# A change to a kernel

A Trainium2 kernel in raw Bass. Each change is traced through the code before it is run; then its result is given, and at the end why.

## The inputs

From the reference program:

~~~python
kernel_name = 'mk_seq_preln_d1_jaxref_r4_b929b8'
~~~

The reference program's inputs, by name, type and shape:

~~~text
L0_attn_x: float32 [4, 2048, 256]
L0_attn_W_in: float32 [1024, 256]
L0_attn_conv_w: float32 [512, 1, 4]
L0_attn_conv_b: float32 [512]
L0_attn_W_x: float32 [33, 512]
L0_attn_W_dt: float32 [512, 1]
L0_attn_b_dt: float32 [512]
L0_attn_A_log: float32 [16]
L0_attn_D: float32 [512]
L0_attn_W_out: float32 [256, 512]
L0_ffn_w1_w: float32 [1024, 256]
L0_ffn_w1_s: float32 [1024]
L0_ffn_w2_w: float32 [1024, 256]
L0_ffn_w2_s: float32 [1024]
L0_ffn_h1_w: float32 [1024, 1024]
L0_ffn_h1_s: float32 [1024]
L0_ffn_h2_w: float32 [1024, 1024]
L0_ffn_h2_s: float32 [1024]
L0_ffn_w3_w: float32 [256, 1024]
L0_ffn_w3_s: float32 [256]
~~~

## The kernel

This version passes the check below. Parts that the changes do not touch are left out, as marked.

~~~python
from contextlib import ExitStack
import concourse.bass as bass
from concourse import mybir
F32 = mybir.dt.float32
ALU = mybir.AluOpType
ACT = mybir.ActivationFunctionType
P = 128
EPS = 1e-5
LOW = -40.0
HIGH = 40.0
T = 256
NT = T // P
TB = 512
NTB = TB // P
def program(nc, x, w_in, conv_w, conv_b, w_x, w_dt, b_dt, a_log, d_skip, w_out,
            w1, s1, w2, s2, h1, t1, h2, t2, w3, s3, x1_dram, out):
    BATCH, SEQ, DIM = x.shape
    DI = w_out.shape[0]
    TAPS = conv_w.shape[-1]
    NS = a_log.shape[0]
    HID = w1.shape[1]
    KD, ET, KH = DIM // P, DI // P, HID // P
    CHUNKS = BATCH * SEQ // T
    PER_SEQ = SEQ // T
    CB = BATCH * SEQ // TB
    HALO = TAPS - 1
    ROW_B, ROW_C, ROW_DT = 0, 32, 64
    assert DIM == 2 * P and DI == 4 * P and NT == 2 and NS % 2 == 0 and CHUNKS % 2 == 0 and CHUNKS >= 4
    x_rows = x.rearrange("b (c n p) d -> p (b c) n d", p=P, n=NT)
    x1_rows = x1_dram.rearrange("b (c n p) d -> p (b c) n d", p=P, n=NT)
    x1_rows_b = x1_dram.rearrange("b (c n p) d -> p (b c) n d", p=P, n=NTB)
    out_rows = out.rearrange("b (c n p) d -> p (b c) n d", p=P, n=NTB)
    with ExitStack() as ctx:
        def sb(name, shape, dt=F32, where=ctx):
            return where.enter_context(nc.sbuf_tensor(name, shape, dt))
        def sem(name):
            return ctx.enter_context(nc.semaphore(name))
        ident = sb("ident", [P, P])
        eps = sb("eps", [P, 1])
        w1_sb = sb("w1_sb", [P, KD, HID])
        w2_sb = sb("w2_sb", [P, KD, HID])
        h1_sb = sb("h1_sb", [P, KH, HID])
        h2_sb = sb("h2_sb", [P, KH, HID])
        w3_sb = sb("w3_sb", [P, KH, DIM])
        scales = sb("scales", [P, 4, KH])
        s3_row = sb("s3_row", [P, DIM])
        a_only = ctx.enter_context(ExitStack())
# ... lines 48 to 81 left out
        gsig = sb("gsig", [P, NT, DI], where=a_only)
        g = sb("g", [P, NT, DI], where=a_only)
        gT = gsig[:].rearrange("p n d -> p (n d)").rearrange("p (e t) -> p e t", t=T)
        x_res = sb("x_res", [P, 2, NT, DIM], where=a_only)
        x1_sb = sb("x1_sb", [P, 2, NT, DIM], where=a_only)
        a_only.close()
        xb = sb("xb", [P, 2, NTB, DIM])
        bn_b = sb("bn_b", [P, NTB, 6])
        mv_b = sb("mv_b", [P, NTB, 2])
        log_var_b = sb("log_var_b", [P, NTB])
        rstd_b = sb("rstd_b", [P, NTB])
        xn_b = sb("xn_b", [P, NTB, DIM])
        xnT_b = sb("xnT_b", [P, KD, TB])
        silu_b = sb("silu_b", [P, 2, TB])
        act1 = sb("act1", [P, KH, TB])
        act2 = sb("act2", [P, KH, TB])
        prod_b = sb("prod_b", [P, NTB, DIM])
        out_sb = sb("out_sb", [P, 2, NTB, DIM])
        banks = ctx.enter_context(nc.psum_tensor("banks", [P, 8, 512], F32))
        decay = [banks[:, 2 * s:2 * s + 2, :].rearrange("p b t -> p (b t)").rearrange("p (e t) -> p e t", t=T) for s in range(2)]
        turned = [banks[:, 4 + n, :] for n in range(NT)]
        front_bank = banks[:, 6, :]
        post_bank = banks[:, 7, :]
        ring = [banks[:, n, :] for n in range(6)]
        weights_in = sem("weights_in")
        mlp_weights_in = sem("mlp_weights_in")
# ... lines 108 to 140 left out
        def after(eng, s, value):
            if not (isinstance(value, int) and value <= 0):
                eng.wait_ge(s, value)
        FJ = 10
        F_XN, F_XP, F_CONV, F_SSM, F_C, F_DT, F_ACC = 0, 1, 3, 5, 6, 7, 8
        PE_FRONT = {2: 0, 3: 1, 4: 2, 5: 3, 6: 4, 9: 5, 10: 6, 11: 7, 12: 8, 14: 9}
        PE_POST = {5: 0, 7: 1, 9: 2}
        PJ = 3
        PAIRS = NS // 2
        def front_job(c, k):
            return FJ * c + k
# ... lines 152 to 159 left out
        LONG, SHORT = PAIRS + PJ, PAIRS
        def post_bank_base(c):
            return 2 if isinstance(c, int) and c == 0 else 2 + SHORT + LONG * (c - 1)
        def post_bank_job(c, job):
            first, last = (isinstance(c, int) and c == n for n in (0, CHUNKS - 1))
            return post_bank_base(c) + post_bank_order(not first, not last)[job]
        def pair_job(c, k):
            if k >= 2:
                return post_bank_job(c, ("b", k))
            if isinstance(c, int) and c == 0:
                return k
            return post_bank_job(c - 1, ("b", PAIRS + k))
        def post_job(c, j):
            if isinstance(c, int) and c == CHUNKS - 1:
                return post_bank_base(c) + LONG - 2 + j
            return post_bank_job(c + 1, ("p", j))
        def bodies(front, scan, post, start, eng):
            def body(c, par, has_front, has_post):
                def between(n):
                    if has_post:
                        post(c - 1, 1 - par, n)
                    if has_front:
                        front(c + 1, 1 - par, n)
                scan(c, par, between, has_front)
            for n in range(NS):
                front(0, 0, n)
            start()
            body(0, 0, True, False)
            body(1, 1, True, True)
            with eng.Fori(1, CHUNKS // 2 - 1) as pair:
                body(2 * pair, 0, True, True)
                body(2 * pair + 1, 1, True, True)
            body(CHUNKS - 2, 0, True, True)
            body(CHUNKS - 1, 1, False, True)
            for n in range(NS):
                post(CHUNKS - 1, 1, n)
# ... lines 196 to 202 left out
        RING = 6
        J_L1, J_H1 = 0, 2 * KH
        J_T = J_H1 + KH
        J_H2 = J_T + KD
        J_OUT = J_H2 + KH
        BJOBS = J_OUT + NTB // 2
# ... lines 209 to 211 left out
        stats_b_ready = sem("stats_b_ready")
        logvar_b_done = sem("logvar_b_done")
        rstd_b_ready = sem("rstd_b_ready")
        xn_b_ready = sem("xn_b_ready")
        ring_full = sem("ring_full")
        ring_taken = [sem(f"ring_taken{n}") for n in range(RING)]
        xnT_b_ready = sem("xnT_b_ready")
        silu_b_ready = sem("silu_b_ready")
        gated_ready = sem("gated_ready")
        hidden1_ready = sem("hidden1_ready")
        hidden2_ready = sem("hidden2_ready")
        prod_ready = sem("prod_ready")
        out_ready = sem("out_ready")
        out_stored = sem("out_stored")
        def ring_job(c, k):
            if isinstance(c, int) and c == CB - 1 and k >= J_H2:
                k -= KD
            return (KD + k) % RING, KD + BJOBS * c + k, BJOBS // RING * c + (KD + k) // RING
        def turn_job(c, d):
            return (d % RING, d, 0) if isinstance(c, int) and c == 0 else ring_job(c - 1, J_T + d)
        def bodies_b(eng, body):
            body(0, 0, True)
            body(1, 1, True)
            with eng.Fori(1, CB // 2 - 1) as pair:
                body(2 * pair, 0, True)
                body(2 * pair + 1, 1, True)
            body(CB - 2, 0, True)
            body(CB - 1, 1, False)
        block = ctx.enter_context(nc.Block())
        @block.sync
        def _(sp):
            sp.dma_start(w_in_sb[:], w_in.rearrange("(k p) n -> p k n", p=P)).then_inc(weights_in, 16)
            sp.dma_start(conv_w_sb[:], conv_w.rearrange("(e p) o k -> p e (o k)", p=P)).then_inc(weights_in, 16)
            for dst, src in ((conv_b_sb, conv_b), (w_dt_sb, w_dt), (b_dt_sb, b_dt), (d_sb, d_skip)):
# ... lines 246 to 254 left out
            def both(first, first_value, second, second_value):
                values = [v if isinstance(v, int) else sp.snap(v) for v in (first_value, second_value)]
                sp.wait_ge(setup, 6)
                after(sp, first, values[0])
                after(sp, second, values[1])
            def load_x(c, par):
                both(xn_ready, c - 1, x_in, 16 * c)
                sp.dma_start(x_sb[:, par:par + 1], x_rows[:, bass.ds(c, 1)]).then_inc(x_in, 16)
            def load_res(c, par):
                both(x1_ready, c - 1, xres_in, 16 * c)
                sp.dma_start(x_res[:, par:par + 1], x_rows[:, bass.ds(c, 1)]).then_inc(xres_in, 16)
            def store_x1(c, par):
                both(x1_ready, c + 1, x1_out, 16 * c)
                sp.dma_start(x1_rows[:, bass.ds(c, 1)], x1_sb[:, par:par + 1]).then_inc(x1_out, 16)
            load_x(0, 0)
            load_x(1, 1)
            load_res(0, 0)
            load_res(1, 1)
            for dst, src in ((w1_sb, w1), (w2_sb, w2), (h1_sb, h1), (h2_sb, h2), (w3_sb, w3)):
                sp.dma_start(dst[:], src.rearrange("(k p) n -> p k n", p=P)).then_inc(mlp_weights_in, 16)
            for k, s in enumerate((s1, s2, t1, t2)):
                sp.dma_start(scales[:, k], s).then_inc(mlp_weights_in, 16)
            sp.dma_start(s3_row[:], s3.rearrange("(o n) -> o n", o=1).to_broadcast([P, DIM])).then_inc(mlp_weights_in, 16)
            load_x(2, 0)
            load_x(3, 1)
# ... lines 280 to 288 left out
            for c in (CHUNKS - 2, CHUNKS - 1):
                store_x1(c, c % 2)
            sp.wait_ge(x1_out, 16 * CHUNKS)
            sp.wait_ge(carry_ready, NS * CHUNKS)
            def load_b(c, par):
                both(out_ready, c - 1, xb_in, 16 * c)
                sp.dma_start(xb[:, par:par + 1], x1_rows_b[:, bass.ds(c, 1)]).then_inc(xb_in, 16)
            def body(c, par, more):
                if more:
                    load_b(c + 1, 1 - par)
                both(out_ready, c + 1, out_stored, 16 * c)
                sp.dma_start(out_rows[:, bass.ds(c, 1)], out_sb[:, par:par + 1]).then_inc(out_stored, 16)
            load_b(0, 0)
            bodies_b(sp, body)
            sp.wait_ge(out_stored, 16 * CB)
        @block.gpsimd
        def _(pool):
            nc.gpsimd.memset(w_x_sb[:], 0.0).then_inc(setup, 1)
            nc.gpsimd.memset(ident[:], 1.0).then_inc(setup, 1)
            nc.gpsimd.memset(eps[:], EPS).then_inc(setup, 1)
            nc.gpsimd.memset(keep[:], 1.0).then_inc(setup, 1)
            nc.gpsimd.memset(carry[:], 0.0).then_inc(setup, 1)
            nc.gpsimd.memset(xp[:], 0.0).then_inc(setup, 1)
            pool.wait_ge(setup, 6)
            nc.gpsimd.affine_select(out=ident[:], in_=ident[:], compare_op=ALU.is_equal, fill=0.0, base=0,
                                    pattern=[[-1, P]], channel_multiplier=1).then_inc(setup, 1)
            nc.gpsimd.memset(keep[:, 0:CHUNKS:PER_SEQ], 0.0).then_inc(setup, 1)
            pool.wait_ge(setup, 8)
            def front(c, par, n):
                if n == NS - 1:
                    pool.wait_ge(dt_ready, c + 1)
                    nc.gpsimd.tensor_tensor(u[:, par], dt[:, par], xc[:], ALU.mult).then_inc(u_ready, 1)
            def scan(c, par, between, more):
                pool.wait_ge(u_ready, c + 1)
                pool.wait_ge(keep_ready, c + 1)
                def carry_out(n):
                    pool.wait_ge(scan_done, NS * c + n + 1)
                    nc.gpsimd.tensor_tensor(carry[:, n, :], h[:, n % 2, :, T - 1],
                                            keep_next[:, par:par + 1].to_broadcast([P, ET]), ALU.mult).then_inc(carry_ready, 1)
                for n in range(NS):
                    if n % 2 == 0:
                        pool.wait_ge(post_taken, pair_job(c, n // 2) + 1)
                    after(pool, scan_done, NS * c + n - 1)
                    nc.gpsimd.tensor_tensor(ub[:, n % 2], u[:, par],
                                            b_row[:, (n // 2) % 2, n % 2:n % 2 + 1, :].to_broadcast([P, ET, T]),
                                            ALU.mult).then_inc(ub_ready, 1)
                    if n >= 1:
                        carry_out(n - 1)
                    between(n)
                carry_out(NS - 1)
            bodies(front, scan, lambda c, par, n: None, lambda: None, pool)
        @block.scalar
        def _(act):
            nc.scalar.preload_act_table_set("natural_log_exp_and_others")
            act.wait_ge(weights_in, 16 * 11)
            nc.scalar.activation(neg_a[:], neg_a[:], ACT.Exp).then_inc(a_ready, 1)
            act.wait_ge(diag_ready, 1)
            act.wait_ge(setup, 8)
            def after_setup(s, value):
                value = value if isinstance(value, int) else act.snap(value)
                act.wait_ge(setup, 8)
                after(act, s, value)
            def take_front(c, k, dst, src):
                act.wait_ge(front_full, front_job(c, k) + 1)
                nc.scalar.activation(dst, src, ACT.Copy).then_inc(front_taken, 1)
            def take_acc(c, par, q):
                after(act, gm_ready, c - 1)
                take_front(c, F_ACC + q, acc[:, par, q], front_bank)
# ... lines 357 to 392 left out
            def post(c, par, n):
                if n == 3:
                    sigmoid(gsig[:], g[:], gm_ready, c + 1, gate_step, 3 * c, act)
                if n in (7, 9):
                    j = (n - 7) // 2
                    act.wait_ge(post_full, post_job(c, j) + 1)
                    nc.scalar.activation(gT[:, 2 * j:2 * j + 2], post_bank.rearrange("p (e t) -> p e t", e=2), ACT.Copy).then_inc(post_taken, 1)
            def scan(c, par, between, more):
                act.wait_ge(dt_ready, c + 1)
                after_setup(carry_ready, NS * (c - 1))
                nc.scalar.activation(keep_next[:, par:par + 1], keep[:, bass.ds(c + 1, 1)], ACT.Copy).then_inc(keep_ready, 1)
                for n in range(NS):
                    if n % 2 == 1:
                        take_pair(c, (n + 1) // 2) if n < NS - 1 else None
                    after(act, scan_done, NS * c + n - 1)
                    nc.scalar.activation(decay[n % 2], dt[:, par], ACT.Exp, scale=neg_a[:, n:n + 1]).then_inc(decay_ready, 1)
                    if n == 1:
                        take_acc(c, par, 1)
                    between(n)
            bodies(front, scan, post, lambda: None, act)
            act.wait_ge(mlp_weights_in, 16 * 10)
            def take(job, dst, func, scale, done):
                bank, place, of_bank = job
                act.wait_ge(ring_full, place + 1)
                nc.scalar.activation(dst, ring[bank], func, scale=scale).then_inc(ring_taken[bank], 1)
                act.wait_ge(ring_taken[bank], of_bank + 1)
                act.sem_inc(done, 1)
            def rstd_of(c):
                act.wait_ge(stats_b_ready, c + 1)
                nc.scalar.activation(log_var_b[:], mv_b[:, :, 1], ACT.Ln, bias=eps[:, 0:1]).then_inc(logvar_b_done, 1)
                act.wait_ge(logvar_b_done, c + 1)
                nc.scalar.activation(rstd_b[:], log_var_b[:], ACT.Exp, scale=-0.5).then_inc(rstd_b_ready, 1)
            def turned_rows(c):
                for d in range(KD):
                    take(turn_job(c, d), xnT_b[:, d], ACT.Copy, 1.0, xnT_b_ready)
            def body(c, par, more):
                for o in range(KH):
                    after(act, gated_ready, KH * c + o - 1)
                    take(ring_job(c, J_L1 + 2 * o), silu_b[:, o % 2], ACT.Silu, scales[:, 0, o:o + 1], silu_b_ready)
                if more:
                    rstd_of(c + 1)
                for o in range(KH):
                    take(ring_job(c, J_H1 + o), act2[:, o], ACT.Gelu, scales[:, 2, o:o + 1], hidden1_ready)
                if more:
                    turned_rows(c + 1)
                for o in range(KH):
                    take(ring_job(c, J_H2 + o), act1[:, o], ACT.Gelu, scales[:, 3, o:o + 1], hidden2_ready)
            rstd_of(0)
            turned_rows(0)
            bodies_b(act, body)
        @block.vector
        def _(dve):
            dve.wait_ge(weights_in, 16 * 11)
# ... lines 446 to 507 left out
            def scan(c, par, between, more):
                def recur(n):
                    dve.wait_ge(decay_ready, NS * c + n + 1)
                    dve.wait_ge(ub_ready, NS * c + n + 1)
                    for q in range(NT):
                        after(dve, turn_full[q], NS * c + n - 1)
                    after(dve, carry_ready, NS * c + n - 1)
                    for e in range(ET):
                        last = nc.vector.tensor_tensor_scan(h[:, n % 2, e], decay[n % 2][:, e], ub[:, n % 2, e],
                                                            carry[:, n, e:e + 1], ALU.mult, ALU.add)
                    last.then_inc(scan_done, 1)
                def add_y(n):
                    for q in range(NT):
                        if n == 0:
                            dve.wait_ge(front_taken, front_job(c, F_ACC) + q + 1)
                        dve.wait_ge(turn_full[q], NS * c + n + 1)
                        after(dve, y_added[q], NS * c + n)
                        nc.vector.scalar_tensor_tensor(out=acc[:, par, q], in0=turned[q], scalar=c_tok[:, par, q, n:n + 1], in1=acc[:, par, q],
                                                       op0=ALU.mult, op1=ALU.add).then_inc(y_added[q], 1)
                recur(0)
                for n in range(NS):
                    if n + 1 < NS:
                        recur(n + 1)
                    add_y(n)
                    between(n)
            bodies(front, scan, post, lambda: None, dve)
            dve.wait_ge(mlp_weights_in, 16 * 10)
            def stats_b(c, par):
                dve.wait_ge(xb_in, 16 * (c + 1))
                for q in range(NTB):
                    last = nc.vector.bn_stats(bn_b[:, q], xb[:, par, q])
                last.then_inc(bn_b_done, 1)
                dve.wait_ge(setup, 8)
                dve.wait_ge(bn_b_done, c + 1)
                for q in range(NTB):
                    last = nc.vector.bn_aggr(mv_b[:, q], bn_b[:, q])
                last.then_inc(stats_b_ready, 1)
            def normalize_b(c, par):
                dve.wait_ge(rstd_b_ready, c + 1)
                for q in range(NTB):
                    last = nc.vector.tensor_scalar(xn_b[:, q], xb[:, par, q], mv_b[:, q, 0:1], rstd_b[:, q:q + 1],
                                                   ALU.subtract, ALU.mult)
                last.then_inc(xn_b_ready, 1)
            def body(c, par, more):
                if more:
                    stats_b(c + 1, 1 - par)
                for o in range(KH):
                    bank, place, of_bank = ring_job(c, J_L1 + 2 * o + 1)
                    dve.wait_ge(silu_b_ready, KH * c + o + 1)
                    dve.wait_ge(ring_full, place + 1)
                    nc.vector.scalar_tensor_tensor(out=act1[:, o], in0=ring[bank], scalar=scales[:, 1, o:o + 1], in1=silu_b[:, o % 2],
                                                   op0=ALU.mult, op1=ALU.mult).then_inc(ring_taken[bank], 1)
                    dve.wait_ge(ring_taken[bank], of_bank + 1)
                    dve.sem_inc(gated_ready, 1)
                if more:
                    normalize_b(c + 1, 1 - par)
                for j in range(NTB // 2):
                    bank, place, of_bank = ring_job(c, J_OUT + j)
                    dve.wait_ge(ring_full, place + 1)
                    nc.vector.tensor_tensor(prod_b[:, 2 * j:2 * j + 2], ring[bank].rearrange("p (n d) -> p n d", n=2),
                                            s3_row[:].rearrange("p (o d) -> p o d", o=1).to_broadcast([P, 2, DIM]),
                                            ALU.mult).then_inc(ring_taken[bank], 1)
                    dve.wait_ge(ring_taken[bank], of_bank + 1)
                after(dve, out_stored, 16 * (c - 1))
                nc.vector.tensor_tensor(out_sb[:, par], prod_b[:], xb[:, par], ALU.add).then_inc(out_ready, 1)
            stats_b(0, 0)
            normalize_b(0, 0)
            bodies_b(dve, body)
        @block.tensor
        def _(pe):
            pe.wait_ge(weights_in, 16 * 11)
            pe.wait_ge(setup, 8)
            pe.wait_ge(diag_ready, 1)
            def select(row):
                return ident[:, row:row + 1].to_broadcast([P, P])
            def front(c, par, n):
# ... lines 584 to 587 left out
                if job == F_XN:
                    pe.wait_ge(xn_ready, c + 1)
                    for q in range(NT):
                        for d in range(KD):
# ... lines 592 to 638 left out
            def pair_rows(c, par, k):
                after(pe, post_taken, pair_job(c, k))
                for j in range(2):
                    last = nc.tensor.matmul(post_bank[:, j * T:(j + 1) * T], select(ROW_B + 2 * k + j), ssm[:, par], start=True, stop=True)
                last.then_inc(post_full, 1)
# ... lines 644 to 658 left out
            def start():
                pair_rows(0, 0, 0)
                pair_rows(0, 0, 1)
            bodies(front, scan, post, start, pe)
            pe.wait_ge(mlp_weights_in, 16 * 10)
            def free(job):
                bank, place, of_bank = job
                after(pe, ring_taken[bank], of_bank)
                return ring[bank]
            def turn_rows(c):
                pe.wait_ge(xn_b_ready, c + 1)
                for d in range(KD):
                    bank = free(turn_job(c, d))
                    for q in range(NTB):
                        last = nc.tensor.transpose(bank[:, q * P:(q + 1) * P], xn_b[:, q, d * P:(d + 1) * P], ident[:])
                    last.then_inc(ring_full, 1)
            def layer(c, job0, weights, rows, rows_ready, count):
                first = RING // 2
                tiles = [list(range(first))] + [[o] for o in range(first, KH)]
                for group in tiles:
                    banks_of = [free(ring_job(c, job0 + o)) for o in group]
                    for k in range(KH):
                        if group[0] == 0:
                            pe.wait_ge(rows_ready, KH * c + k + 1)
                        for o, bank in zip(group, banks_of):
                            last = nc.tensor.matmul(bank, weights[:, k, o * P:(o + 1) * P], rows[:, k], start=(k == 0), stop=(k == KH - 1))
                            if k == KH - 1:
                                last.then_inc(ring_full, 1)
            def body(c, par, more):
                pe.wait_ge(xnT_b_ready, KD * (c + 1))
                for o in range(KH):
                    for i, weights in enumerate((w1_sb, w2_sb)):
                        bank = free(ring_job(c, J_L1 + 2 * o + i))
                        for d in range(KD):
                            last = nc.tensor.matmul(bank, weights[:, d, o * P:(o + 1) * P], xnT_b[:, d], start=(d == 0), stop=(d == KD - 1))
                        last.then_inc(ring_full, 1)
                layer(c, J_H1, h1_sb, act1, gated_ready, KH)
                if more:
                    turn_rows(c + 1)
                layer(c, J_H2, h2_sb, act2, hidden1_ready, KH)
                banks_of = [free(ring_job(c, J_OUT + j)) for j in range(NTB // 2)]
                for half in range(2):
                    for k in range(KH):
                        if half == 0:
                            pe.wait_ge(hidden2_ready, KH * c + k + 1)
                        for j, bank in enumerate(banks_of):
                            q = 2 * j + half
                            last = nc.tensor.matmul(bank[:, half * DIM:(half + 1) * DIM], act1[:, k, q * P:(q + 1) * P], w3_sb[:, k],
                                                    start=(k == 0), stop=(k == KH - 1))
                            if half == 1 and k == KH - 1:
                                last.then_inc(ring_full, 1)
            turn_rows(0)
            bodies_b(pe, body)
_INS = ["x", "w_in", "conv_w", "conv_b", "w_x", "w_dt", "b_dt", "a_log", "d_skip", "w_out",
        "w1", "s1", "w2", "s2", "h1", "t1", "h2", "t2", "w3", "s3"]
def kernel(**inputs):
    import numpy as np
    import concourse.bacc as bacc
    from concourse.bass_utils import run_bass_kernel_spmd
    a = {k[3:]: np.asarray(v) for k, v in inputs.items()}
    def turn(w):
        return np.ascontiguousarray(w.T)
    def columns(v):
        return np.ascontiguousarray(v.reshape(-1, P).T)
    arrays = {
        "x": a["attn_x"], "w_in": turn(a["attn_W_in"]), "conv_w": a["attn_conv_w"], "conv_b": columns(a["attn_conv_b"]),
        "w_x": turn(a["attn_W_x"]), "w_dt": columns(a["attn_W_dt"]), "b_dt": columns(a["attn_b_dt"]),
        "a_log": a["attn_A_log"], "d_skip": columns(a["attn_D"]), "w_out": turn(a["attn_W_out"]),
        "w1": turn(a["ffn_w1_w"]), "s1": columns(a["ffn_w1_s"]), "w2": turn(a["ffn_w2_w"]), "s2": columns(a["ffn_w2_s"]),
        "h1": turn(a["ffn_h1_w"]), "t1": columns(a["ffn_h1_s"]), "h2": turn(a["ffn_h2_w"]), "t2": columns(a["ffn_h2_s"]),
        "w3": turn(a["ffn_w3_w"]), "s3": a["ffn_w3_s"],
    }
    nc = bacc.Bacc("TRN2", target_bir_lowering=False, num_devices=1)
    args = [nc.dram_tensor(f"in_{k}", arrays[k].shape, mybir.dt.from_np(arrays[k].dtype), kind="ExternalInput").ap() for k in _INS]
    x1 = nc.dram_tensor("x1_scratch", arrays["x"].shape, F32, kind="Internal").ap()
    out = nc.dram_tensor("out", arrays["x"].shape, F32, kind="ExternalOutput").ap()
    program(nc, *args, x1, out)
    r = run_bass_kernel_spmd(nc, [{f"in_{k}": arrays[k] for k in _INS}], core_ids=[0])
    return r.results[0]["out"]
~~~

## The check

Each version is built for the chip and then run in the instruction-level simulator with its race detector on. The run must end, and the outputs must be finite and agree with the reference within bounds. A version can fail by a data race, a semaphore race, a deadlock, NaN or inf, wrong values, a read of memory that it has not written, or a refusal by the build. The simulator fills memory that was never written with NaN and refuses most reads of bytes that still belong to an earlier tile.

## Change 1, to the kernel above

~~~diff
--- before.py
+++ after.py
@@ -2,6 +2,8 @@
 import concourse.bass as bass
 from concourse import mybir
 F32 = mybir.dt.float32
+F32R = mybir.dt.float32r
+I32 = mybir.dt.int32
 ALU = mybir.AluOpType
 ACT = mybir.ActivationFunctionType
 P = 128
@@ -24,6 +26,9 @@
     PER_SEQ = SEQ // T
     CB = BATCH * SEQ // TB
     HALO = TAPS - 1
+    PIECE = NT * DI
+    LOW_MASK = 0xFFF
+    FLAG_STEPS = (2 * KD + 2 * KH + KH * DIM // HID) * HID // PIECE + 3
     ROW_B, ROW_C, ROW_DT = 0, 32, 64
     assert DIM == 2 * P and DI == 4 * P and NT == 2 and NS % 2 == 0 and CHUNKS % 2 == 0 and CHUNKS >= 4
     x_rows = x.rearrange("b (c n p) d -> p (b c) n d", p=P, n=NT)
@@ -37,11 +42,11 @@
             return ctx.enter_context(nc.semaphore(name))
         ident = sb("ident", [P, P])
         eps = sb("eps", [P, 1])
-        w1_sb = sb("w1_sb", [P, KD, HID])
-        w2_sb = sb("w2_sb", [P, KD, HID])
-        h1_sb = sb("h1_sb", [P, KH, HID])
-        h2_sb = sb("h2_sb", [P, KH, HID])
-        w3_sb = sb("w3_sb", [P, KH, DIM])
+        mlp_shapes = {"w1": [P, KD, HID], "w2": [P, KD, HID], "h1": [P, KH, HID], "h2": [P, KH, HID], "w3": [P, KH, DIM]}
+        with ExitStack() as as_loaded:
+            full = {name: sb(f"{name}_full", shape, where=as_loaded) for name, shape in mlp_shapes.items()}
+        rounded = {name: sb(f"{name}_rounded", shape, F32R) for name, shape in mlp_shapes.items()}
+        flag = sb("flag", [1, 1], I32)
         scales = sb("scales", [P, 4, KH])
         s3_row = sb("s3_row", [P, DIM])
         a_only = ctx.enter_context(ExitStack())
@@ -82,8 +87,12 @@
         gsig = sb("gsig", [P, NT, DI], where=a_only)
         g = sb("g", [P, NT, DI], where=a_only)
         gT = gsig[:].rearrange("p n d -> p (n d)").rearrange("p (e t) -> p e t", t=T)
+        low_bits = gsig[:].rearrange("p n d -> p (n d)").bitcast(I32)
         x_res = sb("x_res", [P, 2, NT, DIM], where=a_only)
         x1_sb = sb("x1_sb", [P, 2, NT, DIM], where=a_only)
+        low_found = sb("low_found", [P, 1], I32, where=a_only)
+        not_exact = sb("not_exact", [P, 1], where=a_only)
+        ones = sb("ones", [P, 1], where=a_only)
         a_only.close()
         xb = sb("xb", [P, 2, NTB, DIM])
         bn_b = sb("bn_b", [P, NTB, 6])
@@ -91,12 +100,16 @@
         log_var_b = sb("log_var_b", [P, NTB])
         rstd_b = sb("rstd_b", [P, NTB])
         xn_b = sb("xn_b", [P, NTB, DIM])
-        xnT_b = sb("xnT_b", [P, KD, TB])
         silu_b = sb("silu_b", [P, 2, TB])
-        act1 = sb("act1", [P, KH, TB])
-        act2 = sb("act2", [P, KH, TB])
         prod_b = sb("prod_b", [P, NTB, DIM])
         out_sb = sb("out_sb", [P, 2, NTB, DIM])
+        row_shapes = {"xnT_b": [P, KD, TB], "act1": [P, KH, TB], "act2": [P, KH, TB]}
+        with ExitStack() as whole_only:
+            whole = {name: sb(f"{name}_whole", shape, where=whole_only) for name, shape in row_shapes.items()}
+        high = {name: sb(f"{name}_high", shape, F32R) for name, shape in row_shapes.items()}
+        low = {name: sb(f"{name}_low", shape, F32R) for name, shape in row_shapes.items()}
+        WIDE = 4
+        wide = sb("wide", [P, WIDE, TB])
         banks = ctx.enter_context(nc.psum_tensor("banks", [P, 8, 512], F32))
         decay = [banks[:, 2 * s:2 * s + 2, :].rearrange("p b t -> p (b t)").rearrange("p (e t) -> p e t", t=T) for s in range(2)]
         turned = [banks[:, 4 + n, :] for n in range(NT)]
@@ -223,6 +236,35 @@
         prod_ready = sem("prod_ready")
         out_ready = sem("out_ready")
         out_stored = sem("out_stored")
+        wide_ready = sem("wide_ready")
+        high_ready = sem("high_ready")
+        rows_split = sem("rows_split")
+        flag_step = sem("flag_step")
+        count_ready = sem("count_ready")
+        flag_ready = sem("flag_ready")
+        rounded_dve = sem("rounded_dve")
+        rounded_pool = sem("rounded_pool")
+        rounded_act = sem("rounded_act")
+        S_H1, S_T, S_H2 = KH, 2 * KH, 2 * KH + KD
+        SJOBS = 3 * KH + KD
+        assert 2 * SJOBS % WIDE == 0 and (KD + SJOBS * -1 + S_T) % WIDE == 0
+        def split_job(c, k):
+            if isinstance(c, int) and c == CB - 1 and k >= S_H2:
+                k -= KD
+            return KD + SJOBS * c + k
+        def split_turn(c, d):
+            return d if isinstance(c, int) and c == 0 else split_job(c - 1, S_T + d)
+        def wide_slot(par, k):
+            return (KD + SJOBS * par + k) % WIDE
+        def wide_turn_slot(par, d):
+            return wide_slot(1 - par, S_T + d)
+        def on_flag(eng, pass_b):
+            eng.wait_ge(flag_ready, 1)
+            value = eng.value_load(flag[0:1, 0:1])
+            with eng.If(value == 0):
+                pass_b(True)
+            with eng.Else():
+                pass_b(False)
         def ring_job(c, k):
             if isinstance(c, int) and c == CB - 1 and k >= J_H2:
                 k -= KD
@@ -270,7 +312,7 @@
             load_x(1, 1)
             load_res(0, 0)
             load_res(1, 1)
-            for dst, src in ((w1_sb, w1), (w2_sb, w2), (h1_sb, h1), (h2_sb, h2), (w3_sb, w3)):
+            for dst, src in ((full["w1"], w1), (full["w2"], w2), (full["h1"], h1), (full["h2"], h2), (full["w3"], w3)):
                 sp.dma_start(dst[:], src.rearrange("(k p) n -> p k n", p=P)).then_inc(mlp_weights_in, 16)
             for k, s in enumerate((s1, s2, t1, t2)):
                 sp.dma_start(scales[:, k], s).then_inc(mlp_weights_in, 16)
@@ -298,9 +340,11 @@
                     load_b(c + 1, 1 - par)
                 both(out_ready, c + 1, out_stored, 16 * c)
                 sp.dma_start(out_rows[:, bass.ds(c, 1)], out_sb[:, par:par + 1]).then_inc(out_stored, 16)
-            load_b(0, 0)
-            bodies_b(sp, body)
-            sp.wait_ge(out_stored, 16 * CB)
+            def pass_b(exact):
+                load_b(0, 0)
+                bodies_b(sp, body)
+                sp.wait_ge(out_stored, 16 * CB)
+            on_flag(sp, pass_b)
         @block.gpsimd
         def _(pool):
             nc.gpsimd.memset(w_x_sb[:], 0.0).then_inc(setup, 1)
@@ -337,6 +381,11 @@
                     between(n)
                 carry_out(NS - 1)
             bodies(front, scan, lambda c, par, n: None, lambda: None, pool)
+            pool.wait_ge(mlp_weights_in, 16 * 10)
+            def pass_b(exact):
+                if exact:
+                    nc.gpsimd.tensor_copy(rounded["h2"][:], full["h2"][:]).then_inc(rounded_pool, 1)
+            on_flag(pool, pass_b)
         @block.scalar
         def _(act):
             nc.scalar.preload_act_table_set("natural_log_exp_and_others")
@@ -411,35 +460,63 @@
                     between(n)
             bodies(front, scan, post, lambda: None, act)
             act.wait_ge(mlp_weights_in, 16 * 10)
+            def rstd_of(c):
+                act.wait_ge(stats_b_ready, c + 1)
+                nc.scalar.activation(log_var_b[:], mv_b[:, :, 1], ACT.Ln, bias=eps[:, 0:1]).then_inc(logvar_b_done, 1)
+                act.wait_ge(logvar_b_done, c + 1)
+                nc.scalar.activation(rstd_b[:], log_var_b[:], ACT.Exp, scale=-0.5).then_inc(rstd_b_ready, 1)
             def take(job, dst, func, scale, done):
                 bank, place, of_bank = job
                 act.wait_ge(ring_full, place + 1)
                 nc.scalar.activation(dst, ring[bank], func, scale=scale).then_inc(ring_taken[bank], 1)
                 act.wait_ge(ring_taken[bank], of_bank + 1)
                 act.sem_inc(done, 1)
-            def rstd_of(c):
-                act.wait_ge(stats_b_ready, c + 1)
-                nc.scalar.activation(log_var_b[:], mv_b[:, :, 1], ACT.Ln, bias=eps[:, 0:1]).then_inc(logvar_b_done, 1)
-                act.wait_ge(logvar_b_done, c + 1)
-                nc.scalar.activation(rstd_b[:], log_var_b[:], ACT.Exp, scale=-0.5).then_inc(rstd_b_ready, 1)
-            def turned_rows(c):
+            def take_wide(job, row, slot, func, scale):
+                after(act, rows_split, row - WIDE + 1)
+                take(job, wide[:, slot], func, scale, wide_ready)
+            def turned_rows(c, par, exact):
                 for d in range(KD):
-                    take(turn_job(c, d), xnT_b[:, d], ACT.Copy, 1.0, xnT_b_ready)
-            def body(c, par, more):
-                for o in range(KH):
-                    after(act, gated_ready, KH * c + o - 1)
-                    take(ring_job(c, J_L1 + 2 * o), silu_b[:, o % 2], ACT.Silu, scales[:, 0, o:o + 1], silu_b_ready)
-                if more:
-                    rstd_of(c + 1)
-                for o in range(KH):
-                    take(ring_job(c, J_H1 + o), act2[:, o], ACT.Gelu, scales[:, 2, o:o + 1], hidden1_ready)
-                if more:
-                    turned_rows(c + 1)
-                for o in range(KH):
-                    take(ring_job(c, J_H2 + o), act1[:, o], ACT.Gelu, scales[:, 3, o:o + 1], hidden2_ready)
-            rstd_of(0)
-            turned_rows(0)
-            bodies_b(act, body)
+                    if exact:
+                        take_wide(turn_job(c, d), split_turn(c, d), wide_turn_slot(par, d), ACT.Copy, 1.0)
+                    else:
+                        take(turn_job(c, d), whole["xnT_b"][:, d], ACT.Copy, 1.0, xnT_b_ready)
+            def high_gated(c, par, o):
+                row = split_job(c, o)
+                act.wait_ge(wide_ready, row + 1)
+                nc.scalar.activation(high["act1"][:, o], wide[:, wide_slot(par, o)], ACT.Copy).then_inc(high_ready, 1)
+            def pass_b(exact):
+                def body(c, par, more):
+                    for o in range(KH):
+                        if not exact:
+                            after(act, gated_ready, KH * c + o - 1)
+                        elif o >= 2:
+                            act.wait_ge(wide_ready, split_job(c, o - 2) + 1)
+                        take(ring_job(c, J_L1 + 2 * o), silu_b[:, o % 2], ACT.Silu, scales[:, 0, o:o + 1], silu_b_ready)
+                        if exact and o >= 1:
+                            high_gated(c, par, o - 1)
+                    if exact:
+                        high_gated(c, par, KH - 1)
+                    if more:
+                        rstd_of(c + 1)
+                    for o in range(KH):
+                        if exact:
+                            take_wide(ring_job(c, J_H1 + o), split_job(c, S_H1 + o), wide_slot(par, S_H1 + o), ACT.Gelu, scales[:, 2, o:o + 1])
+                        else:
+                            take(ring_job(c, J_H1 + o), whole["act2"][:, o], ACT.Gelu, scales[:, 2, o:o + 1], hidden1_ready)
+                    if more:
+                        turned_rows(c + 1, 1 - par, exact)
+                    for o in range(KH):
+                        if exact:
+                            slot = wide_slot(par, S_H2 + o - (0 if more else KD))
+                            take_wide(ring_job(c, J_H2 + o), split_job(c, S_H2 + o), slot, ACT.Gelu, scales[:, 3, o:o + 1])
+                        else:
+                            take(ring_job(c, J_H2 + o), whole["act1"][:, o], ACT.Gelu, scales[:, 3, o:o + 1], hidden2_ready)
+                if exact:
+                    nc.scalar.activation(rounded["w3"][:], full["w3"][:], ACT.Copy).then_inc(rounded_act, 1)
+                rstd_of(0)
+                turned_rows(0, 0, exact)
+                bodies_b(act, body)
+            on_flag(act, pass_b)
         @block.vector
         def _(dve):
             dve.wait_ge(weights_in, 16 * 11)
@@ -530,7 +607,33 @@
                         recur(n + 1)
                     add_y(n)
                     between(n)
+                    if isinstance(c, int) and c == 0 and n >= 2:
+                        look_at_weights(2 * (n - 2))
+                        look_at_weights(2 * (n - 2) + 1)
+            pieces = [full[name][:].rearrange("p k n -> p (k n)")[:, at:at + PIECE].bitcast(I32)
+                      for name, shape in mlp_shapes.items() for at in range(0, shape[1] * shape[2], PIECE)]
+            assert len(pieces) + 2 <= 2 * NS - 2 and len(pieces) + 3 == FLAG_STEPS
+            def look_at_weights(step):
+                if step == 0:
+                    dve.wait_ge(mlp_weights_in, 16 * 10)
+                    nc.vector.tensor_tensor(low_bits, pieces[0], pieces[1], ALU.bitwise_or).then_inc(flag_step, 1)
+                    nc.vector.memset(ones[:], 1.0).then_inc(flag_step, 1)
+                    return
+                last_or = len(pieces) - 2
+                if step > last_or + 3:
+                    return
+                dve.wait_ge(flag_step, step + 1)
+                if step <= last_or:
+                    nc.vector.tensor_tensor(low_bits, low_bits, pieces[step + 1], ALU.bitwise_or).then_inc(flag_step, 1)
+                elif step == last_or + 1:
+                    nc.vector.tensor_scalar(low_bits, low_bits, LOW_MASK, None, ALU.bitwise_and).then_inc(flag_step, 1)
+                elif step == last_or + 2:
+                    nc.vector.tensor_reduce(low_found[:], low_bits, mybir.AxisListType.X, ALU.max).then_inc(flag_step, 1)
+                else:
+                    nc.vector.tensor_scalar(not_exact[:], low_found[:], 0.0, None, ALU.not_equal).then_inc(flag_step, 1)
             bodies(front, scan, post, lambda: None, dve)
+            dve.wait_ge(count_ready, 1)
+            nc.vector.tensor_copy(flag[:], ring[0][0:1, 0:1]).then_inc(flag_ready, 1)
             dve.wait_ge(mlp_weights_in, 16 * 10)
             def stats_b(c, par):
                 dve.wait_ge(xb_in, 16 * (c + 1))
@@ -548,31 +651,71 @@
                     last = nc.vector.tensor_scalar(xn_b[:, q], xb[:, par, q], mv_b[:, q, 0:1], rstd_b[:, q:q + 1],
                                                    ALU.subtract, ALU.mult)
                 last.then_inc(xn_b_ready, 1)
-            def body(c, par, more):
-                if more:
-                    stats_b(c + 1, 1 - par)
-                for o in range(KH):
-                    bank, place, of_bank = ring_job(c, J_L1 + 2 * o + 1)
-                    dve.wait_ge(silu_b_ready, KH * c + o + 1)
-                    dve.wait_ge(ring_full, place + 1)
-                    nc.vector.scalar_tensor_tensor(out=act1[:, o], in0=ring[bank], scalar=scales[:, 1, o:o + 1], in1=silu_b[:, o % 2],
-                                                   op0=ALU.mult, op1=ALU.mult).then_inc(ring_taken[bank], 1)
-                    dve.wait_ge(ring_taken[bank], of_bank + 1)
-                    dve.sem_inc(gated_ready, 1)
-                if more:
-                    normalize_b(c + 1, 1 - par)
-                for j in range(NTB // 2):
-                    bank, place, of_bank = ring_job(c, J_OUT + j)
-                    dve.wait_ge(ring_full, place + 1)
-                    nc.vector.tensor_tensor(prod_b[:, 2 * j:2 * j + 2], ring[bank].rearrange("p (n d) -> p n d", n=2),
-                                            s3_row[:].rearrange("p (o d) -> p o d", o=1).to_broadcast([P, 2, DIM]),
-                                            ALU.mult).then_inc(ring_taken[bank], 1)
-                    dve.wait_ge(ring_taken[bank], of_bank + 1)
-                after(dve, out_stored, 16 * (c - 1))
-                nc.vector.tensor_tensor(out_sb[:, par], prod_b[:], xb[:, par], ALU.add).then_inc(out_ready, 1)
-            stats_b(0, 0)
-            normalize_b(0, 0)
-            bodies_b(dve, body)
+            def gate(c, par, o, exact):
+                bank, place, of_bank = ring_job(c, J_L1 + 2 * o + 1)
+                dve.wait_ge(silu_b_ready, KH * c + o + 1)
+                dve.wait_ge(ring_full, place + 1)
+                if exact:
+                    row = split_job(c, o)
+                    after(dve, rows_split, row - WIDE + 1)
+                    dst = wide[:, wide_slot(par, o)]
+                else:
+                    dst = whole["act1"][:, o]
+                nc.vector.scalar_tensor_tensor(out=dst, in0=ring[bank], scalar=scales[:, 1, o:o + 1], in1=silu_b[:, o % 2],
+                                               op0=ALU.mult, op1=ALU.mult).then_inc(ring_taken[bank], 1)
+                dve.wait_ge(ring_taken[bank], of_bank + 1)
+                dve.sem_inc(wide_ready if exact else gated_ready, 1)
+            def take_high(row, slot, dst):
+                dve.wait_ge(wide_ready, row + 1)
+                nc.vector.tensor_copy(dst, wide[:, slot]).then_inc(high_ready, 1)
+            def take_low(row, slot, high_part, dst):
+                dve.wait_ge(high_ready, row + 1)
+                nc.vector.tensor_tensor(dst, wide[:, slot], high_part.bitcast(F32), ALU.subtract).then_inc(rows_split, 1)
+            def split(name, o, row, slot):
+                take_high(row, slot, high[name][:, o])
+                take_low(row, slot, high[name][:, o], low[name][:, o])
+            def split_turned(c, par):
+                for d in range(KD):
+                    split("xnT_b", d, split_turn(c, d), wide_turn_slot(par, d))
+            def low_gated(c, par, o):
+                take_low(split_job(c, o), wide_slot(par, o), high["act1"][:, o], low["act1"][:, o])
+            def pass_b(exact):
+                def body(c, par, more):
+                    if more:
+                        stats_b(c + 1, 1 - par)
+                    for o in range(KH):
+                        gate(c, par, o, exact)
+                        if exact and o >= 1:
+                            low_gated(c, par, o - 1)
+                    if exact:
+                        low_gated(c, par, KH - 1)
+                    if more:
+                        normalize_b(c + 1, 1 - par)
+                    if exact:
+                        for o in range(KH):
+                            split("act2", o, split_job(c, S_H1 + o), wide_slot(par, S_H1 + o))
+                        if more:
+                            split_turned(c + 1, 1 - par)
+                        for o in range(KH):
+                            split("act1", o, split_job(c, S_H2 + o), wide_slot(par, S_H2 + o - (0 if more else KD)))
+                    for j in range(NTB // 2):
+                        bank, place, of_bank = ring_job(c, J_OUT + j)
+                        dve.wait_ge(ring_full, place + 1)
+                        nc.vector.tensor_tensor(prod_b[:, 2 * j:2 * j + 2], ring[bank].rearrange("p (n d) -> p n d", n=2),
+                                                s3_row[:].rearrange("p (o d) -> p o d", o=1).to_broadcast([P, 2, DIM]),
+                                                ALU.mult).then_inc(ring_taken[bank], 1)
+                        dve.wait_ge(ring_taken[bank], of_bank + 1)
+                    after(dve, out_stored, 16 * (c - 1))
+                    nc.vector.tensor_tensor(out_sb[:, par], prod_b[:], xb[:, par], ALU.add).then_inc(out_ready, 1)
+                if exact:
+                    for name in ("w1", "w2", "h1"):
+                        nc.vector.tensor_copy(rounded[name][:], full[name][:]).then_inc(rounded_dve, 1)
+                stats_b(0, 0)
+                normalize_b(0, 0)
+                if exact:
+                    split_turned(0, 0)
+                bodies_b(dve, body)
+            on_flag(dve, pass_b)
         @block.tensor
         def _(pe):
             pe.wait_ge(weights_in, 16 * 11)
@@ -660,6 +803,9 @@
                 pair_rows(0, 0, 0)
                 pair_rows(0, 0, 1)
             bodies(front, scan, post, start, pe)
+            pe.wait_ge(flag_step, FLAG_STEPS)
+            last = nc.tensor.matmul(ring[0][0:1, 0:1], not_exact[:], ones[:], start=True, stop=True)
+            last.then_inc(count_ready, 1)
             pe.wait_ge(mlp_weights_in, 16 * 10)
             def free(job):
                 bank, place, of_bank = job
@@ -672,43 +818,71 @@
                     for q in range(NTB):
                         last = nc.tensor.transpose(bank[:, q * P:(q + 1) * P], xn_b[:, q, d * P:(d + 1) * P], ident[:])
                     last.then_inc(ring_full, 1)
-            def layer(c, job0, weights, rows, rows_ready, count):
-                first = RING // 2
-                tiles = [list(range(first))] + [[o] for o in range(first, KH)]
-                for group in tiles:
-                    banks_of = [free(ring_job(c, job0 + o)) for o in group]
-                    for k in range(KH):
-                        if group[0] == 0:
-                            pe.wait_ge(rows_ready, KH * c + k + 1)
-                        for o, bank in zip(group, banks_of):
-                            last = nc.tensor.matmul(bank, weights[:, k, o * P:(o + 1) * P], rows[:, k], start=(k == 0), stop=(k == KH - 1))
-                            if k == KH - 1:
-                                last.then_inc(ring_full, 1)
-            def body(c, par, more):
-                pe.wait_ge(xnT_b_ready, KD * (c + 1))
-                for o in range(KH):
-                    for i, weights in enumerate((w1_sb, w2_sb)):
-                        bank = free(ring_job(c, J_L1 + 2 * o + i))
-                        for d in range(KD):
-                            last = nc.tensor.matmul(bank, weights[:, d, o * P:(o + 1) * P], xnT_b[:, d], start=(d == 0), stop=(d == KD - 1))
-                        last.then_inc(ring_full, 1)
-                layer(c, J_H1, h1_sb, act1, gated_ready, KH)
-                if more:
-                    turn_rows(c + 1)
-                layer(c, J_H2, h2_sb, act2, hidden1_ready, KH)
-                banks_of = [free(ring_job(c, J_OUT + j)) for j in range(NTB // 2)]
-                for half in range(2):
-                    for k in range(KH):
-                        if half == 0:
-                            pe.wait_ge(hidden2_ready, KH * c + k + 1)
-                        for j, bank in enumerate(banks_of):
-                            q = 2 * j + half
-                            last = nc.tensor.matmul(bank[:, half * DIM:(half + 1) * DIM], act1[:, k, q * P:(q + 1) * P], w3_sb[:, k],
-                                                    start=(k == 0), stop=(k == KH - 1))
-                            if half == 1 and k == KH - 1:
-                                last.then_inc(ring_full, 1)
-            turn_rows(0)
-            bodies_b(pe, body)
+            def pass_b(exact):
+                def weights_of(name):
+                    return rounded[name] if exact else full[name]
+                def parts_of(name):
+                    return (high[name], low[name]) if exact else (whole[name],)
+                def wait_row(c, k, first_split, rows_ready):
+                    if exact:
+                        pe.wait_ge(rows_split, split_job(c, first_split + k) + 1)
+                    else:
+                        pe.wait_ge(rows_ready, KH * c + k + 1)
+                def layer(c, job0, weights, rows, first_split, rows_ready):
+                    first = RING // 2
+                    tiles = [list(range(first))] + [[o] for o in range(first, KH)]
+                    parts = parts_of(rows)
+                    for group in tiles:
+                        banks_of = [free(ring_job(c, job0 + o)) for o in group]
+                        for k in range(KH):
+                            if group[0] == 0:
+                                wait_row(c, k, first_split, rows_ready)
+                            for o, bank in zip(group, banks_of):
+                                for i, part in enumerate(parts):
+                                    last = nc.tensor.matmul(bank, weights[:, k, o * P:(o + 1) * P], part[:, k],
+                                                            start=(k + i == 0), stop=(k == KH - 1 and i == len(parts) - 1))
+                                if k == KH - 1:
+                                    last.then_inc(ring_full, 1)
+                def body(c, par, more):
+                    if exact:
+                        pe.wait_ge(rows_split, split_turn(c, KD - 1) + 1)
+                    else:
+                        pe.wait_ge(xnT_b_ready, KD * (c + 1))
+                    parts = parts_of("xnT_b")
+                    for o in range(KH):
+                        for j, weights in enumerate((weights_of("w1"), weights_of("w2"))):
+                            bank = free(ring_job(c, J_L1 + 2 * o + j))
+                            for d in range(KD):
+                                for i, part in enumerate(parts):
+                                    last = nc.tensor.matmul(bank, weights[:, d, o * P:(o + 1) * P], part[:, d],
+                                                            start=(d + i == 0), stop=(d == KD - 1 and i == len(parts) - 1))
+                            last.then_inc(ring_full, 1)
+                    layer(c, J_H1, weights_of("h1"), "act1", 0, gated_ready)
+                    if more:
+                        turn_rows(c + 1)
+                    if exact and isinstance(c, int) and c == 0:
+                        pe.wait_ge(rounded_pool, 1)
+                        pe.wait_ge(rounded_act, 1)
+                    layer(c, J_H2, weights_of("h2"), "act2", S_H1, hidden1_ready)
+                    banks_of = [free(ring_job(c, J_OUT + j)) for j in range(NTB // 2)]
+                    parts = parts_of("act1")
+                    w3_of = weights_of("w3")
+                    for half in range(2):
+                        for k in range(KH):
+                            if half == 0:
+                                wait_row(c, k, S_H2, hidden2_ready)
+                            for j, bank in enumerate(banks_of):
+                                q = 2 * j + half
+                                for i, part in enumerate(parts):
+                                    last = nc.tensor.matmul(bank[:, half * DIM:(half + 1) * DIM], part[:, k, q * P:(q + 1) * P], w3_of[:, k],
+                                                            start=(k + i == 0), stop=(k == KH - 1 and i == len(parts) - 1))
+                                if half == 1 and k == KH - 1:
+                                    last.then_inc(ring_full, 1)
+                turn_rows(0)
+                if exact:
+                    pe.wait_ge(rounded_dve, 3)
+                bodies_b(pe, body)
+            on_flag(pe, pass_b)
 _INS = ["x", "w_in", "conv_w", "conv_b", "w_x", "w_dt", "b_dt", "a_log", "d_skip", "w_out",
         "w1", "s1", "w2", "s2", "h1", "t1", "h2", "t2", "w3", "s3"]
 def kernel(**inputs):
~~~

### Trace

1. Hunks in order.
 - Constants: `F32R`, `I32`, `PIECE`, `LOW_MASK`, `FLAG_STEPS`.
 - SBUF: weights become `full` (scope closed at once) and `rounded` (F32R), plus `flag`. `low_bits` is a view of `gsig`; `low_found`, `not_exact`, `ones` join `a_only`.
 - Phase B rows become `whole` (closed), `high`, `low` and a four-slot `wide`.
 - Nine semaphores, the `split_job` arithmetic, `on_flag`.
 - SP, Pool, ACT, DVE and PE get `pass_b(exact)` in both arms of an If. DVE scans weight bits in chunk 0. PE sums `not_exact` into `ring[0][0:1, 0:1]`.

2. Shapes. `BJOBS // RING * c` needs 4*KH+4 to be a multiple of 6, and KH = 8 fits with HID = 1024. Pieces of 1024 words: 2+2+8+8+2 = 22. `FLAG_STEPS` is (4+16+2)*1024/1024+3 = 25 = 22+3. NS = 16 satisfies 24 <= 30. SJOBS = 26: 52 % 4 = 0 and (2-26+16) % 4 = 0, so the asserts hold.

3. Space after `a_only`, in KiB per partition. Weights 8+8+32+32+8 = 88. Phase B: xb 8, xn 4, silu 4, prod 4, out 8, high 36, low 36, wide 8, total 108. With about 2 for small tensors this is 198, against 208 usable per the Trainium skill's SBUF page. Phase A gains only the small `flag`, `low_found`, `not_exact` and `ones`.

4. Aliases. Is `rounded` over `full` a hazard? The scope closes and the same shapes are allocated in the same order, so each name sits on its own bytes and every rounding copy is exactly in place. `whole` lies on `high` the same way, and only one arm runs.

5. Weight inspection. Step 0 waits `mlp_weights_in` 160 (5+4+1 DMAs). SP issues these before `load_x(2, 0)`, so chunk 0 can meet the wait. Step 0 gives `flag_step` 2; step 1 waits 2 and gives 3; step 20 ORs piece 21 and gives 22; steps 21, 22 and 23 give 23, 24 and 25. Calls at n = 2..15 reach step 27, and steps past 23 return. Every in-place step waits for the step before it. PE waits 25, which is reached. The masked maximum is at most 4095, exact in the fp32 ALU.

6. Does `low_bits` collide with `gsig`? Chunk 0 has `has_post` False; ACT first writes `gsig` in chunk 1 after `gm_ready`. Step 23's wait proves the reduce finished before DVE moves past chunk 0, and the later gate work follows it. Parts of front are left out; the printed users of `gsig` are all in post.

7. Flag. PE's 1x1 matmul goes into bank 0, which was `decay[0]`. Could ACT or DVE still use it? PE's last post work needs chunk CHUNKS-1 turned and gated, hence all scans finished (the turn lines are left out, but `turn_full` and `gT` imply it). `count_ready` orders DVE's fp32-to-int copy. PE's next bank-0 write, `turn_rows(0)`, follows `flag_ready`. All five engines wait `flag_ready` before `value_load`, and `flag` is written once, outside `a_only`. `ones` and `not_exact` are read before any phase B write. SP still waits `x1_out` and `carry_ready` before `xb`.

8. Rounding. DVE copies w1, w2 and h1 (`rounded_dve` 3), Pool h2, ACT w3. PE waits 3 before the bodies, then pool and act before the first H2 layer of chunk 0, so w3 is covered too. Pool touches only SBUF. Each F32R matmul pairs a rounded weight with `high` or `low`, all written as F32R by compute engines.

9. Row numbering. Turned rows of chunk 0 are 0, 1. Chunk 0: gates 2..9, act2 10..17, next turned 18, 19, act1 20..27. Chunk 1 gates start at 28. The last chunk subtracts KD from the H2 rows, and its slot uses the same subtraction. Slots: gate 0 of chunk 1 is (2+26) % 4 = 0 = 28 % 4; turned row 18 is (2+16) % 4 = 2 = 18 % 4; chunk 0's first turned rows give 44 % 4 = 0, then 1. All agree.

10. `wide` reuse. A writer of row r waits `rows_split` at r-3, which means row r-4 was subtracted, and its high copy preceded that through `high_ready`. For gate 4 of chunk 0 (row 6) the wait is 3, met by `low_gated(0)`, issued after gate 1. No circular wait.

11. L1 loop across ACT and DVE. ACT runs silu(o), then high(o-1); DVE runs gate(o), then low(o-1). Gate(o) needs silu(o); high(o-1) needs gate(o-1); low(o-1) needs high(o-1), which follows silu(o). Silu(o) needs gate(o-2). This advances. The removed `gated_ready` wait for o = 0, 1 is covered: ACT already passed `high_gated(c-1, 7)`, so gates 6 and 7 finished reading `silu_b`.

12. Can two engines' increments race on `wide_ready` or `high_ready`? ACT's act2 rows need H1 results, which need all eight act1 rows split, after all DVE gates. DVE gates of chunk c+1 follow its own splits of chunk c. For `high_ready`, DVE turned rows precede gate 0, and DVE act2 rows follow `low_gated(7)`. Each hand-over is ordered; `rows_split` has DVE alone.

13. Reuse of `high`/`low` act1. H2 results overwrite it only after a `ring_full` from H2, hence after H1 on PE, whose matmuls complete in program order by the Trainium skill's TensorE page. Chunk c+1's gate waits an L1 `ring_full` behind OUT of c. act2 and xnT follow the same pattern: turned rows come after H1, past all L1 reads.

14. Deadlock over the banks. H1 tile 3 needs bank releases from ACT's `take_wide`, which needs DVE splits; DVE first normalizes, which needs `rstd_of(c+1)`, issued by ACT before its H1 takes. `turn_rows` needs `xn_b_ready`, issued before the splits. OUT waits act1 splits, which precede DVE's product loop. Everything advances.

15. Accumulation. `start=(k + i == 0)` is true only for the first high part, and stop only at the last low part. OUT's half 1 starts after half 0 finished in that bank. The value is high*w + low*w with exact weights when the low 12 bits are zero; otherwise the full fp32 arm runs.

16. Weighing. No fault was followed to a failure. The riskiest new access is the count matmul into bank 0, closed by PE's place after all turns and by `flag_ready` before the bank is reused. What remains is builder acceptance of the If around a Fori, of an empty Pool arm, and of F32R aliases. The forecast is a pass.

Verdict before the run: it passes the check (chance of passing: 77 in 100).

### Result

The version passed the check.

## Why change 1 passed

A near version deadlocked:

~~~text
DeadlockException: Deadlock detected!
simulate(): machine quiescent with 9 timeline(s) still parked — deadlock:
  The program has branches, so an instruction said to be still to come may never run.
  Core 0: DVE is stuck at I-4170 (EventSemaphore, just before kernel.py:602): flag_step (Sem161) is 25 and must be >= 26. Everything found on this core that adds to it has run; DVE I-4151 (TensorScalarPtr, kernel.py:631) is the last in program order.
[cut]
~~~

From that version to this one:

~~~diff
--- before.py
+++ after.py
@@ -620,6 +620,8 @@
                     nc.vector.memset(ones[:], 1.0).then_inc(flag_step, 1)
                     return
+                last_or = len(pieces) - 2
+                if step > last_or + 3:
+                    return
                 dve.wait_ge(flag_step, step + 1)
-                last_or = len(pieces) - 2
                 if step <= last_or:
                     nc.vector.tensor_tensor(low_bits, low_bits, pieces[step + 1], ALU.bitwise_or).then_inc(flag_step, 1)
@@ -628,5 +630,5 @@
                 elif step == last_or + 2:
                     nc.vector.tensor_reduce(low_found[:], low_bits, mybir.AxisListType.X, ALU.max).then_inc(flag_step, 1)
-                elif step == last_or + 3:
+                else:
                     nc.vector.tensor_scalar(not_exact[:], low_found[:], 0.0, None, ALU.not_equal).then_inc(flag_step, 1)
             bodies(front, scan, post, lambda: None, dve)
~~~

The easiest place to break was the count of `flag_step`. `look_at_weights` is called twice for each n from 2 to NS - 1 of chunk 0, so with NS = 16 it gets steps 0 to 27, while the scan has work only up to `last_or + 3`. With 22 pieces `last_or` is 20. Step 0 adds 2; steps 1 to 23 add 1 each, so the semaphore ends at 25, which is `FLAG_STEPS`, the value PE waits for.

Steps 24 to 27 have no instruction. `if step > last_or + 3: return` stands before `dve.wait_ge(flag_step, step + 1)`, so they emit no wait.

In the near version the wait came first and the branches only skipped the work. Step 24 ran through its wait at 25; step 25 asked for 26. The message shows just that: DVE stuck, `flag_step` 25, must be >= 26, and the last adder found is a `TensorScalarPtr`, which fits the `not_equal` of step 23. DVE is the only engine whose printed lines add to `flag_step`, so it waited on itself and the other parked timelines followed. The rule comes from the code and the message: a wait must not ask for more than the value already reached plus the increments that can still come.

On a chip. No chip run of this version is shown, and a pass in the simulator leaves that open.

The trace in hindsight. Step 5 decided it: it ran the calls to step 27, found the total 25 and noted that "steps past 23 return". It did not say that the return must precede the wait, which is the near version's whole fault.

The counts hold: 22 pieces, 25 increments, 26 split rows, and the `wide` slots recount correctly. Step 14 names the wrong tile: with KH = 8, H1 tile 3 is ring job 19 of its chunk, and its bank was last held by L1 job 13, which DVE's `gate` for o = 6 releases. The first H1 tile that waits for a release by ACT's `take_wide` is tile 6 (job 22, after job 16), and from there the step's argument holds.

Steps 6 and 7 rested partly on left-out lines (front, the turn lines), as they said. Step 2 took HID = 1024 and NS = 16, as the printed input shapes give them; 25 in the message agrees with 22 pieces, and a wait for 26 needs step 25, hence NS of at least 15. The pass settles step 16's doubts about the If around a Fori, the empty Pool arm and the F32R aliases, for the build and simulator only.

To carry over. When a loop hands out more numbered steps than there is work, check that the surplus steps leave before their semaphore wait, and compare the largest value waited for with the sum of the increments.
